# A change to a kernel

A Trainium2 kernel in raw Bass. Each change is traced through the code before it is run; then its result is given, and at the end why.

## The inputs

From the reference program:

~~~python
kernel_name = 'mk_adj_ffn_d2_adj_r2_1663c5'
~~~

The reference program's inputs, by name, type and shape:

~~~text
x: float32 [128, 64, 128]
adj: int32 [64, 64]
L0_gnn_w_qkv: float32 [128, 384]
L0_gnn_ln1_g: float32 [128]
L0_gnn_ln1_b: float32 [128]
L0_gnn_ln2_g: float32 [128]
L0_gnn_ln2_b: float32 [128]
L0_gnn_w1: float32 [128, 128]
L0_gnn_b1: float32 [128]
L0_gnn_w2: float32 [128, 128]
L0_gnn_b2: float32 [128]
L0_ffn_ln1_w: float32 [128]
L0_ffn_ln2_w: float32 [128]
L0_ffn_wq: float32 [128, 128]
L0_ffn_wk: float32 [64, 128]
L0_ffn_wv: float32 [64, 128]
L0_ffn_wo: float32 [128, 128]
L0_ffn_router_w: float32 [8, 128]
L0_ffn_w1: float32 [8, 341, 128]
L0_ffn_w2: float32 [8, 128, 341]
L0_ffn_w3: float32 [8, 341, 128]
L1_gnn_W1: float32 [128, 128]
L1_gnn_W2: float32 [128, 128]
L1_gnn_W3: float32 [128, 128]
L1_ffn_Wg: float32 [128, 8]
L1_ffn_bg: float32 [8]
L1_ffn_W1: float32 [8, 128, 512]
L1_ffn_b1: float32 [8, 512]
L1_ffn_W2: float32 [8, 512, 128]
L1_ffn_b2: float32 [8, 128]
~~~

## The kernel

This version passes the check below. Parts that the changes do not touch are left out, as marked.

~~~python
from collections import namedtuple
from contextlib import ExitStack
import concourse.bass as bass
from concourse import mybir
F32 = mybir.dt.float32
BF16 = mybir.dt.bfloat16
I32 = mybir.dt.int32
ALU = mybir.AluOpType
ACT = mybir.ActivationFunctionType
AX = mybir.AxisListType
FRAMES, NODES, C = 128, 64, 128
PAIRS = FRAMES // 2
PG = 4
GROUPS = PAIRS // PG
GT = PG * 128
PB = 2 * PG
EPS_LN = 1e-5
EPS_RMS = 1e-6
H0, D0 = 8, 16
H1, KV1, D1 = 4, 2, 32
NE = 8
HID1 = 341
HID2 = 512
TILE = 256
CAP = PAIRS * 128 + TILE
HALF = TILE // 2
FULL = 2 * PAIRS * 128 // TILE - 1
# ... lines 28 to 33 stand in the diff
SPARE = (2 * SPARE_FULL + TILES - FULL + 1) // 2
TRASH = (NE + SPARE) * TILE
CH1 = [(0, 128), (128, 128), (256, 85)]
CH2 = [(128 * i, 128) for i in range(4)]
TAKEN = []
class Signal:
    def __init__(self, sem, per):
        self.sem, self.per = sem, per
    def now(self, g, j=0):
        return self.sem, (g + 3) * self.per + (j + 1)
    def before(self, g, j=None, turns=1):
        return self.sem, (g + 3 - turns) * self.per + (self.per if j is None else j + 1)
def take_semaphore(ctx, nc, name):
    sem = ctx.enter_context(nc.semaphore(name))
    TAKEN.append(sem)
    return sem
# ... lines 50 to 61 left out
def open_signals(eng, signals):
    for s in signals:
        eng.sem_inc(s.sem, 3 * s.per)
def turns(eng, first, last, body):
    with eng.Fori(first, last) as g:
# ... lines 67 to 69 left out
def skewed(eng, step, first=2, ahead=2):
# ... lines 71 to 73 left out
    with eng.Fori(first // 2, end) as turn:
# ... lines 75 to 84 left out
def runs_batch(t):
    return not isinstance(t, int) or 0 <= t < GROUPS // 2
# ... lines 87 to 89 left out
def build(nc, A, out):
    TAKEN.clear()
    with ExitStack() as ctx:
        def sb(name, shape, dt=F32):
            return ctx.enter_context(nc.sbuf_tensor(name, shape, dt))
        x = sb("x", [128, PAIRS, C])
        ident = sb("ident", [128, 128])
# ... lines 97 to 105 left out
        nobody = sb("nobody", [128, TRASH // 128, ROW])
# ... lines 107 to 123 left out
        list1, list2 = [nc.dram_tensor(f"dispatch{i}", ((NE + 1) * CAP, ROW), F32, kind="Internal").ap() for i in (1, 2)]
# ... lines 125 to 151 left out
        c = dict(ident=ident, identb=identb, half=half, rev=rev, tri=tri, ones=ones, adj=adj, ids=ids, nobody=nobody,
# ... lines 153 to 155 left out
        T = Tables(ctx, nc)
        ahead = Ahead(ctx, nc, "ahead", max(A[n].shape[-1] for n in ("c_wall1", "c_wall2")))
        with ExitStack() as attention_ctx:
            sizes = dict(s=1024, pt=1024, v0=1088, v1=1088, y=GT, yT=GT, sq=GT, fT=GT)
            common = {n: attention_ctx.enter_context(nc.sbuf_tensor("common_" + n, [128, size], F32)) for n, size in sizes.items()}
# ... lines 161 to 169 left out
def norm_stats(dve, src, st, mv, ve, bn, agg, vs, g, eps, gate, waits=()):
# ... lines 171 to 177 left out
    for p in range(PG):
        dve.bn_aggr(mv[:, p, :], st[:, p, :]).then_inc(agg.sem, 1)
    dve.wait_ge(*agg.now(g, PG - 1))
    dve.tensor_scalar(ve[:, :], mv[:, :, 1], eps, None, ALU.add).then_inc(vs.sem, 1)
def phase_gnn0(nc, A, x, c, banks, behind, early, attention, common):
    ident, identb, half, maskb, adj, nobody = (c[n] for n in "ident identb half maskb adj nobody".split())
    with ExitStack() as ctx:
        def sb(name, shape, dt=F32):
            return ctx.enter_context(nc.sbuf_tensor("g0_" + name, shape, dt))
        def sig(name, per=1):
            return Signal(take_semaphore(ctx, nc, "g0_" + name), per)
# ... lines 189 to 196 left out
        mv0, mv1, mv2 = [sb(f"mv{i}", [128, PG, 2]) for i in range(3)]
        ve0, ve1, ve2 = [sb(f"ve{i}", [128, PG]) for i in range(3)]
        rs0 = [sb(f"rs0{i}", [128, PG]) for i in range(2)]
        rs1, rs2 = [sb(f"rs{i}", [128, PG]) for i in (1, 2)]
# ... lines 201 to 215 left out
        masks = take_semaphore(ctx, nc, "g0_masks")
        q_zero = take_semaphore(ctx, nc, "g0_q_zero")
        v_zero = take_semaphore(ctx, nc, "g0_v_zero")
# ... lines 219 to 246 left out
        bT, bQ0, bQ1, bF, bS0, bS1, bPT, bO = banks
        x_dram = early["x_dram"]
        with nc.Block() as block:
# ... lines 250 to 265 left out
            def _(act):
                act.dma_start(ident[:, :], A["c_ident"]).then_inc(early["first"], 16)
# ... lines 268 to 280 left out
        with nc.Block() as block:
# ... lines 282 to 291 left out
            def _(pe):
                xTv = xT[:, :].rearrange("c (p f n) -> c p f n", p=PG, f=2)
                def head_T(i):
# ... lines 295 to 300 left out
                    for p in range(PG):
                        ins = pe.transpose(bT[:, 128 * p:128 * p + 128], xn[i % 4][:, p, :], ident[:, :])
# ... lines 303 to 346 left out
                def probs_T(i, p):
# ... lines 348 to 351 left out
                    for hp in range(4):
                        ins = pe.transpose(bPT[:, 128 * hp:128 * hp + 128],
                                           s[:, p % 2, 2 * hp:2 * hp + 2, :].rearrange("p h m -> p (h m)"), ident[:, :])
                    ins.then_inc(pe_pt.sem, 1)
                def mix(i, p, b):
                    if not runs(i):
                        return
                    pe.wait_ge(*pt_ready.now(i, p))
                    pe.wait_ge(*v_ready.now(i, 1))
                    pe.wait_ge(*o_ready.now(i, p - 1))
                    w = 2 * (D0 + 1)
                    for hp in range(4):
                        for f in range(2):
                            ins = pe.matmul(bO[64 * f:64 * f + 64, w * hp:w * hp + w],
                                            pt[:, p % 2, hp, 64 * f:64 * f + 64],
                                            vs[b][:, 2 * p + f, hp, :, :].rearrange("m h d -> m (h d)"),
                                            start=(hp == 0), stop=True, skip_group_check=True)
                    ins.then_inc(pe_o.sem, 1)
                def ffn_T(i):
# ... lines 371 to 377 left out
                    for p in range(PG):
                        ins = pe.transpose(bT[:, 128 * p:128 * p + 128], y1[:, p, :], ident[:, :])
# ... lines 380 to 396 left out
                def step(g, b):
# ... lines 398 to 402 left out
                    mix(g, 0, b)
# ... lines 404 to 406 left out
                    mix(g, 1, b)
# ... lines 408 to 410 left out
                    mix(g, 2, b)
# ... lines 412 to 414 left out
                    mix(g, 3, b)
# ... lines 416 to 430 left out
            def _(act):
                def head_xT(i):
# ... lines 433 to 436 left out
                    act.activation(xT[:, :], bT[:, :], ACT.Copy).then_inc(xT_ready.sem, 1)
                def head_xn(i):
                    if not runs(i):
                        return
                    act.wait_ge(*off_ready.now(i))
                    if i > 3:
                        act.wait_ge(*t_ready.now(i - 4))
                    for p in range(PG):
                        act.activation(xn[i % 4][:, p, :], xp(i, p), ACT.Identity, bias=off[i % 2][:, p:p + 1],
                                       scale=rs0[i % 2][:, p:p + 1]).then_inc(xn_ready.sem, 1)
# ... lines 447 to 491 left out
                def ffn_T(i):
# ... lines 493 to 496 left out
                    act.activation(y1T[:, :], bT[:, :], ACT.Copy).then_inc(y1T_ready.sem, 1)
# ... lines 498 to 505 left out
                def step(g, b):
# ... lines 507 to 520 left out
                    head_xn(g + 2)
# ... lines 522 to 538 left out
            def _(dve):
# ... lines 540 to 565 left out
                def norm(i, p, b):
                    if not runs(i):
                        return
                    bv = bO[:, 0:H0 * (D0 + 1)].rearrange("n (h d) -> n h d", h=H0)
                    dve.wait_ge(*pe_o.now(i, p))
                    dve.wait_ge(*o_ready.now(i, p - 2))
                    dve.reciprocal(rc[:, p % 2, :], bv[:, :, D0]).then_inc(rc_ready.sem, 1)
                    dve.wait_ge(*rc_ready.now(i, p))
                    if p == 0:
                        dve.wait_ge(*y1m.before(i, turns=2))
                    m = rc[:, p % 2, :]
                    dve.tensor_tensor(ts[b][:, p, :].rearrange("n (h d) -> n h d", h=H0), bv[:, :, 0:D0],
                                      bass.AP(m.tensor, m.offset, [m.ap[0], [1, H0], [0, D0]]), ALU.mult)\
                       .then_inc(o_ready.sem, 1)
# ... lines 580 to 617 left out
                def step(g, b):
                    if g == -1:
                        dve.wait_ge(early["first"], 16 * 4)
                        dve.tensor_copy(identb[:, :], ident[:, :]).then_inc(masks, 1)
# ... lines 622 to 626 left out
                    norm(g - 1, 3, 1 - b)
# ... lines 628 to 630 left out
                    norm(g, 0, b)
# ... lines 632 to 634 left out
                    norm(g, 1, b)
# ... lines 636 to 638 left out
                    norm(g, 2, b)
# ... lines 640 to 642 left out
                def tail(part):
                    b = (GROUPS - 1) % 2
                    if part == 0:
                        norm(GROUPS - 1, PG - 1, b)
# ... lines 647 to 766 left out
class Routing:
    def __init__(self, ctx, nc, name, consts, state):
        def sb(n, shape, dt=F32):
            return ctx.enter_context(nc.sbuf_tensor(f"{name}_{n}", shape, dt))
        def sig(n, per=1):
            return Signal(take_semaphore(ctx, nc, f"{name}_{n}"), per)
        self.c, self.state = consts, state
        self.lg = sb("lg", [128, PB, NE])
        self.eq = sb("eq", [128, PB, NE])
        self.m = sb("m", [128, 2, PB])
        self.key = sb("key", [128, 2, PB])
        self.oh = sb("oh", [128, 2, PB, NE])
        self.both = sb("both", [128, PB, NE], BF16)
        self.d = sb("d", [128, PAIRS, NE + 1])
        self.z = sb("z", [128, PAIRS])
        self.rows = sb("rows", [128, PB + 1, NE])
        self.pick = sb("pick", [128, 2, PB, NE])
        self.posf = sb("posf", [128, 2, PB])
        self.pos = [sb(f"pos{i}", [128, 2, PB], I32) for i in range(2)]
        self.step = sig("step", 12)
        self.both_ready = sig("both_ready")
        self.d_ready = sig("d_ready", 2)
        self.e_ready = sig("e_ready")
        self.wstep = sig("wstep", 5)
        self.pstep = sig("pstep", 5)
        self.pe_logits = sig("pe_logits")
        self.pe_rank = sig("pe_rank")
        self.gate = sig("gate")
        self.landed = [take_semaphore(ctx, nc, f"{name}_landed{i}") for i in range(2)]
        self.dve_signals = [self.step, self.both_ready, self.d_ready, self.wstep, self.pstep]
        self.act_signals = [self.e_ready]
        self.pe_signals = [self.pe_logits, self.pe_rank]
        self.tagged = sig("tagged", 2)
        self.pool_signals = [self.tagged]
    def tensor_logits(self, pe, bank, flatT, wr, half):
        lo = NE * PG * half
        for p in range(PG):
            i = pe.matmul(bank[:, lo + NE * p:lo + NE * p + NE], flatT[:, 128 * p:128 * p + 128], wr[:, :],
                          start=(p == 0 and half == 0), stop=True, skip_group_check=True)
        i.then_inc(self.pe_logits.sem, 1)
    def tensor_rank(self, pe, t, bank):
        pe.wait_ge(*self.both_ready.now(t))
        pe.wait_ge(*self.step.now(t, 0))
        r = bank[:, 64:64 + NE * (PB + 1)]
        pe.matmul(r[:, 0:NE * PB], self.c["tri"][:, :], self.both[:, :, :].rearrange("t p e -> t (p e)"),
                  start=True, stop=False, skip_group_check=True)
        for q in range(PB):
            m = self.both[:, q, :]
            i = pe.matmul(r[:, NE * (q + 1):NE * (PB + 1)], self.c["ones"][:, :],
                          bass.AP(m.tensor, m.offset, [m.ap[0], [0, PB - q], [1, NE]]),
                          start=False, stop=(q == PB - 1), skip_group_check=True)
        i.then_inc(self.pe_rank.sem, 1)
    def vector_choose(self, dve, t, bank, with_z):
        c = self.c
        def over_e(ap):
            return bass.AP(ap.tensor, ap.offset, [ap.ap[0], [1, PB], [0, NE]])
        rev = bass.AP(c["rev"], 0, [c["rev"][:, :].ap[0], [0, PB], [1, NE]])
        s = self.step
        dve.wait_ge(*self.pe_logits.now(2 * t + 1))
        bv = bank[:, 0:NE * PB].rearrange("t (p e) -> t p e", p=PB)
        if self.state.get("bias") is not None:
            b = self.state["bias"]
            dve.tensor_tensor(self.lg[:, :, :], bv, bass.AP(b, 0, [b[:, :].ap[0], [0, PB], [1, NE]]), ALU.add)\
# ... lines 830 to 862 left out
        d = self.d[:, bass.ds(t * PB, PB), :]
# ... lines 864 to 893 left out
    def vector_rows(self, dve, t, bank):
        base = self.state["base"]
        s = self.pstep
        dve.wait_ge(*self.pe_rank.now(t))
        dve.wait_ge(*s.before(t))
        b = base[:, :]
        dve.tensor_tensor(self.rows[:, :, :], bank[:, 64:64 + NE * (PB + 1)].rearrange("t (p e) -> t p e", e=NE),
                          bass.AP(b.tensor, b.offset, [b.ap[0], [0, PB + 1], [1, NE]]), ALU.add).then_inc(s.sem, 1)
        dve.wait_ge(*s.now(t, 0))
        dve.tensor_copy(base[:, :], self.rows[:, PB, :]).then_inc(s.sem, 1)
        r = self.rows[:, 0:PB, :]
        dve.tensor_tensor(self.pick[:, :, :, :].rearrange("t k p e -> t k (p e)"),
                          self.oh[:, :, :, :].rearrange("t k p e -> t k (p e)"),
                          bass.AP(r.tensor, r.offset, [r.ap[0], [0, 2], [1, PB * NE]]), ALU.mult).then_inc(s.sem, 1)
        dve.wait_ge(*s.now(t, 2))
        dve.tensor_reduce(self.posf[:, :, :], self.pick[:, :, :, :], AX.X, ALU.add).then_inc(s.sem, 1)
        dve.wait_ge(*s.now(t, 3))
        self.wait_landed(dve, t - 2)
        dve.tensor_copy(self.pos[t % 2][:, :, :], self.posf[:, :, :]).then_inc(s.sem, 1)
    def wait_landed(self, eng, t):
        if t >= 0:
            eng.wait_ge(self.landed[t % 2], (t // 2 + 1) * (16 * 2 * PB))
    def pool_tag(self, pool, t, flat):
        pool.wait_ge(*self.tagged.before(t, turns=2))
        pool.wait_ge(*self.step.now(t, 4))
        pool.sem_inc(self.gate.sem, 1)
        pool.tensor_copy(flat[:, :, C], self.c["ids"][:, bass.ds(t * PB, PB)]).then_inc(self.tagged.sem, 1)
        pool.tensor_copy(flat[:, :, C + 1], self.key[:, 0, :]).then_inc(self.tagged.sem, 1)
    def pool_scatter(self, pool, t, first, last, flat, dest):
        pool.wait_ge(*self.pstep.now(t, 4))
        pool.wait_ge(*self.tagged.now(t, 1))
# ... lines 925 to 930 stand in the diff
        for t in range(GROUPS // 2 - 2, GROUPS // 2):
            self.wait_landed(pool, t)
class Tables:
    links = 28
    def __init__(self, ctx, nc):
        def sb(n, shape, dt=F32):
            return ctx.enter_context(nc.sbuf_tensor("tab_" + n, shape, dt))
        self.tail = sb("tail", [128, NE], I32)
        self.cneg = sb("cneg", [128, NE])
        self.ti, self.tj = sb("ti", [128, NE], I32), sb("tj", [128, NE], I32)
        self.tf, self.th = sb("tf", [128, NE]), sb("th", [128, NE])
        self.first, self.own = sb("first", [128, NE + 1]), sb("own", [128, NE + 1])
        self.step = sb("step", [128, 2, NE])
        self.left, self.cumleft = sb("left", [128, NE]), sb("cumleft", [128, NE])
        self.cm, self.cum = sb("cm", [128, NE, NE]), sb("cum", [128, NE])
        self.ge, self.go = sb("ge", [128, TILES, NE]), sb("go", [128, TILES, NE])
# ... lines 947 to 949 left out
    def signals(self, ctx, nc, name):
        self.chain, self.filled = [take_semaphore(ctx, nc, f"{name}_{n}") for n in ("chain", "filled")]
    def vector(self, dve, c, base, counted):
# ... lines 953 to 957 left out
        HPE = CAP // HALF
# ... lines 959 to 1008 left out
class Ahead:
    def __init__(self, ctx, nc, name, width):
        self.w = ctx.enter_context(nc.sbuf_tensor(f"{name}_w", [128, width], F32))
        self.xg = ctx.enter_context(nc.sbuf_tensor(f"{name}_xg", [128, 2, ROW], F32))
        self.probe = ctx.enter_context(nc.sbuf_tensor(f"{name}_probe", [128, 1], F32))
        self.loaded = {n: ctx.enter_context(nc.semaphore(f"{name}_{n}_loaded")) for n in ("m1", "m2")}
    def sync(self, sp, name, T, R, wall, rows_in):
        sp.wait_ge(T.chain, T.links)
        at = sp.value_load(T.table[0:1, 0, 0:1], min_val=0, max_val=(NE + 1) * (CAP // HALF) - 2)
# ... lines 1018 to 1021 left out
        sp.dma_start(self.xg[:, :, :], rows_in.rearrange("(a p) c -> a p c", p=HALF)[bass.ds(at, 2), :, :].rearrange("a p c -> p a c"))\
# ... lines 1023 to 1025 left out
def attention_parts(ctx, nc, W, x, vn, psum, banks, c, T, state, dest, early, later, common, ahead, wall):
    ident, identb, half = c["ident"], c["identb"], c["half"]
    def sb(name, shape, dt=F32):
        return ctx.enter_context(nc.sbuf_tensor("a1_" + name, shape, dt))
    def sig(name, per=1):
        return Signal(take_semaphore(ctx, nc, "a1_" + name), per)
# ... lines 1032 to 1036 left out
    st, mv = sb("st", [128, PG, 6]), sb("mv", [128, PG, 2])
# ... lines 1038 to 1055 left out
    flat = [common[n][:, 0:PB * ROW].rearrange("n (p c) -> n p c", p=PB) for n in ("v0", "v1")]
    fT = common["fT"]
    gate, act_gate = sig("gate"), sig("act_gate")
    setup = take_semaphore(ctx, nc, "a1_setup")
    R = Routing(ctx, nc, "a1r", c, state)
# ... lines 1061 to 1081 left out
    bT, bP0, bP1, bR, bS0, bS1, bO0, bO1 = banks
# ... lines 1083 to 1085 left out
    made = take_semaphore(ctx, nc, "a1_made")
# ... lines 1087 to 1115 left out
    def xt(i, p):
        return x[:, bass.ds(i * PG + p, 1), :].rearrange("p a c -> p (a c)")
# ... lines 1118 to 1121 left out
    def tensor(pe, free_S, tail):
        def head_T(i):
# ... lines 1124 to 1132 left out
            for p in range(PG):
                ins = pe.transpose(bT[:, 128 * p:128 * p + 128], h[:, p, :], ident[:, :])
# ... lines 1135 to 1147 left out
        def turned_T(i):
# ... lines 1149 to 1152 left out
            for n in range(2):
                for p in range(PG):
                    ins = pe.transpose(P_BANKS[n][:, 128 * p:128 * p + 128], r[:, p, n, :], ident[:, :])
# ... lines 1156 to 1175 left out
        def probs_T(i, u):
# ... lines 1177 to 1179 left out
            for n in range(4):
                ins = pe.transpose(S_BANKS[u][:, 128 * n:128 * n + 128],
                                   s[:, u, n, :, :].rearrange("n k m -> n (k m)"), ident[:, :])
            ins.then_inc(pe_pt.sem, 1)
        def mix(i, b):
            if not runs(i):
                return
            pe.wait_ge(*x2_ready.before(i))
            pe.wait_ge(*y_ready.before(i))
            w = KV1 * (D1 + 1)
            for u in range(2):
                pe.wait_ge(*pt_ready.now(i, u))
                for n in range(4):
                    fr = 4 * u + n
                    ins = pe.matmul(O_BANKS[fr % 2][:, w * (fr // 2):w * (fr // 2) + w], pt[:, fr, :],
                                    vs[b][:, fr, :, :].rearrange("m k d -> m (k d)"),
                                    start=(fr < 2), stop=True, skip_group_check=True)
            ins.then_inc(pe_o.sem, 1)
        def out_T(i):
# ... lines 1199 to 1205 left out
            for p in range(PG):
                ins = pe.transpose(bT[:, 128 * p:128 * p + 128], y[:, p, :, :, :].rearrange("n r k d -> n (r k d)"),
                                   ident[:, :])
# ... lines 1209 to 1217 left out
        def flat_T(i, b):
            if not runs(i):
                return
            if runs(i + 1):
                pe.wait_ge(*yT_ready.now(i + 1))
            pe.wait_ge(*flat_ready.now(i, PG - 1))
            for p in range(PG):
                ins = pe.transpose(bT[:, 128 * p:128 * p + 128], flat[b // 2][:, PG * (b % 2) + p, 0:C], ident[:, :])
            ins.then_inc(pe_fT.sem, 1)
        def logits(i, t, b):
# ... lines 1228 to 1232 left out
            R.tensor_logits(pe, bR, fT, wr, b % 2)
        def step(g, b, h):
# ... lines 1235 to 1239 left out
            if b % 2 == 0 and runs_batch(h - 2):
                R.tensor_rank(pe, h - 2, bR)
# ... lines 1242 to 1245 left out
            flat_T(g - 2, (b - 2) % 4)
# ... lines 1247 to 1252 left out
            mix(g, b % 2)
        return step
    def scalar(act, tail):
        def head_T(i):
# ... lines 1257 to 1263 left out
            act.activation(hT[:, :], bT[:, :], ACT.Copy).then_inc(hT_ready.sem, 1)
# ... lines 1265 to 1302 left out
        def out_T(i):
# ... lines 1304 to 1307 left out
            act.activation(yT[:, :], bT[:, :], ACT.Copy).then_inc(yT_ready.sem, 1)
# ... lines 1309 to 1325 left out
        def out_flat(i, t, b):
# ... lines 1327 to 1331 left out
            for p in range(PG):
                act.activation(flat[b // 2][:, PG * (b % 2) + p, 0:C], vt(i, p), ACT.Copy, scale=root[:, 2, p:p + 1]).then_inc(flat_ready.sem, 1)
        def flat_T(i):
            if not runs(i):
                return
            act.wait_ge(*pe_fT.now(i))
            act.wait_ge(*R.pe_logits.before(i))
            act.activation(fT[:, :], bT[:, :], ACT.Copy, scale=ln2w[:, 0:1]).then_inc(fT_ready.sem, 1)
        def step(g, b, h):
# ... lines 1341 to 1349 left out
            flat_T(g - 2)
# ... lines 1351 to 1359 left out
    def vector(dve, x_ready, tail):
        def head_stats(i):
            if not runs(i):
                return
            norm_stats(dve, lambda p: xt(i, p), st, mv, pin[:, 0, :], bn, part, vs_ready, i, EPS_LN, gate,
# ... lines 1365 to 1369 left out
        def head_vn(i):
# ... lines 1371 to 1373 left out
            for p in range(PG):
                dve.tensor_scalar(vt(i, p), xt(i, p), mv[:, p, 0:1], root[:, 0, p:p + 1],
# ... lines 1376 to 1417 left out
        def norm(i):
            if not runs(i):
                return
            ov = both_o[:, :, 0:2 * H1 * (D1 + 1)].rearrange("n f (h d) -> n f h d", d=D1 + 1)
            dve.wait_ge(*pe_o.now(i))
            dve.wait_ge(*y_ready.before(i))
            dve.reciprocal(rc[:, :, :], ov[:, :, :, D1]).then_inc(rc_ready.sem, 1)
            dve.wait_ge(*rc_ready.now(i))
            dve.wait_ge(*pe_yT.before(i))
            for f in range(2):
                for n in range(REP):
                    rows = slice(64 * n, 64 * n + 64)
                    m = rc[rows, f, :]
                    dve.tensor_tensor(y[64 * f:64 * f + 64, :, n, :, :],
                                      ov[rows, f, :, 0:D1].rearrange("n (p k) d -> n p k d", k=KV1),
                                      bass.AP(m.tensor, m.offset, [m.ap[0], [KV1, PG], [1, KV1], [0, D1]]), ALU.mult)\
                       .then_inc(y_ready.sem, 1)
# ... lines 1435 to 1447 left out
        def step(g, b, h):
# ... lines 1449 to 1456 left out
            if b % 2 == 0 and runs_batch(h - 2):
                R.vector_rows(dve, h - 2, bR)
# ... lines 1459 to 1464 left out
            if b % 2 == 1 and runs_batch(h - 1):
                R.vector_choose(dve, h - 1, bR, True)
# ... lines 1467 to 1469 left out
            norm(g)
            if g == 0:
                tail(4)
            out_ms(g - 1)
        return step
    def gpsimd(pool):
        def roots(g):
            if not runs_root(g):
                return
            lo, hi = (0 if runs(g + 2) else 2), (3 if runs(g - 2) else 2)
            if runs(g + 2):
                pool.wait_ge(*in_ready.now(g + 2))
                pool.wait_ge(*vn_ready.before(g + 2))
                pool.wait_ge(*h_ready.before(g + 2))
            if runs(g - 2):
                pool.wait_ge(*ms_ready.now(g - 2))
                pool.wait_ge(*flat_ready.before(g - 2))
# ... lines 1487 to 1499 stand in the diff
        act.activation(ahead.probe[:, :], ident[:, 0:1], ACT.Silu)
    def vector_end(dve):
        T.vector(dve, c, state["base"], R.pstep.now(GROUPS // 2 - 1, 4))
        R.vector_weights(dve, True)
    def gpsimd_end(pool):
        R.pool_tail(pool)
    def sync(sp):
        T.sync(sp, c, dest)
        ahead.sync(sp, "m1", T, R, wall, dest)
    return Parts(prepare_pool, prepare_dve, open_pool, open_dve, open_act, open_pe, tensor, scalar, scalar_end, vector,
                 vector_end, gpsimd, gpsimd_end, sync, hT_ready)
def phase_experts(nc, banks, c, T, state, rows_in, rows_out, wall, swiglu, name, x, late, scale, ahead):
    chunks = CH1 if swiglu else CH2
    HID = HID1 if swiglu else HID2
# ... lines 1514 to 1516 left out
    ident = c["ident"]
    with ExitStack() as ctx:
        def sb(n, shape, dt=F32):
            return ctx.enter_context(nc.sbuf_tensor(f"{name}_{n}", shape, dt))
        def sig(n, per=UN):
            return Signal(take_semaphore(ctx, nc, f"{name}_{n}"), per)
        def raw(n):
            return take_semaphore(ctx, nc, f"{name}_{n}")
        w = [ahead.w] + [sb(f"w{i}", [128, NW]) for i in range(1, UN)]
        xg = [ahead.xg] + [sb(f"xg{i}", [128, 2, ROW]) for i in range(1, UN)]
# ... lines 1527 to 1542 left out
        HPE = CAP // HALF
        bT, bY = banks[0], banks[7]
# ... lines 1545 to 1553 left out
        def sent(g, j):
            if not isinstance(g, int):
                return g * 32
            return sum(16 * halves(i, j) for i in range(g) if j < tiles_in(i))
        def here(eng, g, j):
            if j == 0 and isinstance(g, int) and g == 0:
                eng.wait_ge(ahead.loaded[name], 32)
            else:
                eng.wait_ge(loaded[j], g * 32 if j == 0 else (g + 1) * 32)
        with nc.Block() as block:
            @block.sync
            def _(sp):
                def read(g, j):
                    if j == 0 and isinstance(g, int) and g == 0:
                        return
                    at = sp.value_load(table[0:1, 0, bass.ds(g * UN + j, 1)], min_val=0, max_val=(NE + 1) * HPE - 2)
# ... lines 1570 to 1574 left out
                    sp.dma_start(xg[j][:, 0:n, :], list_halves[bass.ds(at, n), :, :].rearrange("a p c -> p a c")).then_inc(loaded[j], 16)
# ... lines 1576 to 1583 left out
            def _(pool):
                def body(g):
                    for j in range(tiles_in(g)):
# ... lines 1587 to 1589 left out
                        for t in range(halves(g, j)):
                            pool.indirect_dma_start(
                                out=rows_out, out_offset=bass.IndirectOffsetOnAxis(ap=dsti[j][:, t:t + 1], axis=0),
                                in_=yb[j][:, t, :], in_offset=None).then_inc(stored[j], 16)
# ... lines 1594 to 1596 left out
                for j in range(UN):
                    pool.wait_ge(stored[j], sent(TURNS, j))
            @block.tensor
            def _(pe):
                open_signals(pe, [pe_x, pe_up, pe_down])
                def x_T(g, j):
# ... lines 1603 to 1606 left out
                    for t in range(halves(g, j)):
                        i = pe.transpose(bT[:, 128 * t:128 * t + 128], xg[jj][:, t, 0:C], ident[:, :])
# ... lines 1609 to 1635 left out
                def body(g, first=False, last=False):
                    n = tiles_in(g)
                    for j in range(n):
                        up(g, j)
                        if not (last and j == n - 1):
# ... lines 1641 to 1646 left out
                for g in range(LIKE, TURNS):
                    body(g, last=g == TURNS - 1)
                down(TURNS - 1, LAST - 1)
            @block.scalar
            def _(act):
                open_signals(act, [xT_ready, act_done])
                def x_T(g, j):
# ... lines 1654 to 1656 left out
                    if scale is None:
                        act.activation(xT[j % 2][:, 0:rows], bT[:, 0:rows], ACT.Copy).then_inc(xT_ready.sem, 1)
                    else:
                        act.activation(xT[j % 2][:, 0:rows], bT[:, 0:rows], ACT.Copy, scale=scale[:, 0:1]).then_inc(xT_ready.sem, 1)
                def body(g, last=False):
                    n = tiles_in(g)
                    for j in range(n):
# ... lines 1664 to 1677 left out
                        if not (last and j == n - 1):
# ... lines 1679 to 1681 left out
                for g in range(LIKE, TURNS):
                    body(g, last=g == TURNS - 1)
            @block.vector
            def _(dve):
# ... lines 1686 to 1697 left out
                def late_add(g, j):
                    xt = x[:, bass.ds(g * UN + j, 1), :]
                    dve.tensor_tensor(xt, xt, late[:, bass.ds(g * UN + j, 1), :], ALU.add)
# ... lines 1701 to 1715 left out
                def where(g, j):
                    here(dve, g, j)
                    if not isinstance(g, int) or g > 0:
                        dve.wait_ge(stored[j], sent(g, j))
# ... lines 1720 to 1726 left out
                def stored_before(g, j):
                    gg = g - 1 if j < 0 else g
                    if not isinstance(gg, int) or gg > 0:
                        dve.wait_ge(stored[j % UN], sent(gg, j % UN))
# ... lines 1731 to 1738 left out
class Combine:
    def __init__(self, ctx, nc, name, state, rows, depth=2):
# ... lines 1741 to 1743 left out
        self.landed = [take_semaphore(ctx, nc, f"{name}_landed{i}") for i in range(depth)]
        self.mixed = Signal(take_semaphore(ctx, nc, f"{name}_mixed"), 2 * PG)
        self.gate = take_semaphore(ctx, nc, f"{name}_gate")
        self.dve_signals = [self.mixed]
    def fetch(self, eng, turn):
        for b in range(self.depth):
            g = turn * self.depth + b
            if not isinstance(turn, int) or turn > 0:
                eng.wait_ge(*self.mixed.before(g, turns=self.depth))
            eng.sem_inc(self.gate, 1)
            for k in range(2):
                eng.dma_start(self.ys[b][:, k, :, :], self.rows[:, k, bass.ds(g * PG, PG), :]).then_inc(self.landed[b], 16)
    def vector_mix(self, dve, g, b, x):
        w = self.state["w"]
        dve.wait_ge(self.landed[b], (g - b) * (32 // self.depth) + 32)
        for k in range(2):
            if k:
                dve.wait_ge(*self.mixed.now(g, PG - 1))
            for p in range(PG):
                xt = x[:, bass.ds(g * PG + p, 1), :].rearrange("p a c -> p (a c)")
                dve.scalar_tensor_tensor(out=xt, in0=self.ys[b][:, k, p, :], scalar=w[:, k, bass.ds(g * PG + p, 1)], in1=xt,
                                         op0=ALU.mult, op1=ALU.add).then_inc(self.mixed.sem, 1)
def phase_gnn1(nc, W, x, banks, c, T, state1, rows1, state2, dest, ahead, wall):
    ident, identb, half, adj = c["ident"], c["identb"], c["half"], c["adj"]
    with ExitStack() as ctx:
        def sb(name, shape, dt=F32):
            return ctx.enter_context(nc.sbuf_tensor("g1_" + name, shape, dt))
        def sig(name, per=1):
            return Signal(take_semaphore(ctx, nc, "g1_" + name), per)
        w1, w2, w3, wg, bg = (W[n] for n in "w1 w2 w3 wg bg".split())
        mask = sb("mask", [128, NODES], BF16)
        st, mv = sb("st", [128, 2, PG, 6]), sb("mv", [128, 2, PG, 2])
        ve, rs = sb("ve", [128, 2, PG]), sb("rs", [128, 2, PG])
        xn = sb("xn", [128, PG, C])
        xT = sb("xT", [128, GT])
        h1, h2 = sb("h1", [128, GT]), sb("h2", [128, GT])
        h3 = sb("h3", [128, PG, C + 1])
        e0 = sb("e0", [128, PG, NODES])
        e1 = sb("e1", [128, PG, NODES])
        mx = sb("mx", [128, PG])
        s = sb("s", [128, PG, NODES])
        pr = sb("pr", [128, PG, 2, NODES])
# ... lines 1786 to 1792 stand in the diff
        T.signals(ctx, nc, "g1t")
        M = Combine(ctx, nc, "g1c", state1, rows1)
        bn, part, vs = [sig("bn0", PG), sig("bn1", PG)], [sig("part0", PG), sig("part1", PG)], [sig("vs0"), sig("vs1")]
        xn_ready, h3_ready = sig("xn_ready", PG), sig("h3_ready")
        e_steps = sig("e_steps", 3)
        rc_ready, o_ready, x3_ready = sig("rc_ready", 2), sig("o_ready", PG), sig("x3_ready")
        flat_ready = sig("flat_ready", PG)
        gate = sig("gate")
        dve_signals = bn + part + vs + [xn_ready, e_steps, rc_ready, x3_ready, flat_ready]\
            + R.dve_signals + M.dve_signals
        xT_ready, h12_ready, p_ready, pt_ready, fT_ready = sig("xT_ready"), sig("h12_ready", 2), sig("p_ready", 2), sig("pt_ready"), sig("fT_ready")
        own_ready = sig("own_ready", 2)
        act_signals = [xT_ready, h12_ready, h3_ready, own_ready, p_ready, pt_ready, o_ready, fT_ready] + R.act_signals
# ... lines 1806 to 1809 left out
        bT, bH1, bH2, bH3, bE, bO0, bO1, bR = banks
# ... lines 1811 to 1830 left out
        def xt(i, p):
            return x[:, bass.ds(i * PG + p, 1), :].rearrange("p a c -> p (a c)")
        with nc.Block() as block:
            @block.tensor
            def _(pe):
                def head_T(i):
# ... lines 1837 to 1840 left out
                    for p in range(PG):
                        ins = pe.transpose(bT[:, 128 * p:128 * p + 128], xn[:, p, :], ident[:, :])
# ... lines 1843 to 1866 left out
                def probs_T(i):
                    if not runs(i):
                        return
                    pe.wait_ge(*o_ready.before(i))
                    pe.wait_ge(*p_ready.now(i, 1))
                    for p in range(PG):
                        ins = pe.transpose(bE[:, 128 * p:128 * p + 128], pr[:, p, :, :].rearrange("n f m -> n (f m)"), ident[:, :])
                    ins.then_inc(pe_pt.sem, 1)
                def mix(i):
                    if not runs(i):
                        return
                    pe.wait_ge(*o_ready.before(i))
                    pe.wait_ge(*pt_ready.now(i))
                    pe.wait_ge(*h3_ready.now(i))
                    for u, bank in enumerate([bO0, bO1]):
                        for n in range(2):
                            p = 2 * u + n
# ... lines 1884 to 1897 stand in the diff
                        return
                    pe.wait_ge(*fT_ready.now(i))
                    if b % 2 == 0:
                        pe.wait_ge(*R.pstep.before(t, 0))
                    R.tensor_logits(pe, bR, fT, wg, b % 2)
                def step(g, b, h):
# ... lines 1904 to 1914 stand in the diff
            def _(act):
                def head(i):
                    if not runs(i):
                        return
                    act.wait_ge(*pe_xT.now(i))
                    act.wait_ge(*pe_h.before(i))
                    act.activation(xT[:, :], bT[:, :], ACT.Copy).then_inc(xT_ready.sem, 1)
                    for n, (bank, h) in enumerate([(bH1, h1), (bH2, h2)]):
                        act.wait_ge(*pe_h.now(i, n))
                        act.wait_ge(*pe_e.before(i))
                        act.activation(h[:, :], bank[:, :], ACT.Copy).then_inc(h12_ready.sem, 1)
                def head_h3(i):
                    if not runs(i):
                        return
# ... lines 1929 to 1963 left out
                def flat_T(i):
                    if not runs(i):
                        return
                    act.wait_ge(*pe_fT.now(i))
                    act.wait_ge(*R.pe_logits.before(i))
                    act.activation(fT[:, :], bT[:, :], ACT.Copy).then_inc(fT_ready.sem, 1)
                def step(g, b, h):
# ... lines 1971 to 1974 left out
                    flat_T(g - 1)
# ... lines 1976 to 1979 left out
                act.activation(ahead.probe[:, :], ident[:, 0:1], ACT.Gelu)
            @block.vector
            def _(dve):
                def head_x(i, b):
                    if runs(i):
                        M.vector_mix(dve, i, b, x)
                def head_stats(i):
                    if not runs(i):
                        return
                    norm_stats(dve, lambda p: xt(i, p), st[:, 0, :, :], mv[:, 0, :, :], ve[:, 0, :], bn[0], part[0],
                               vs[0], i, EPS_LN, gate, [M.mixed.now(i, 2 * PG - 1), root_ready.before(i)])
                def head_xn(i):
                    if not runs(i):
                        return
                    dve.wait_ge(*root_ready.now(i))
                    dve.wait_ge(*pe_xT.before(i))
                    for p in range(PG):
                        dve.tensor_scalar(xn[:, p, :], xt(i, p), mv[:, 0, p, 0:1], rs[:, 0, p:p + 1],
                                          ALU.subtract, ALU.mult).then_inc(xn_ready.sem, 1)
# ... lines 1999 to 2012 left out
                def norm(i):
                    if not runs(i):
                        return
                    for u, bank in enumerate([bO0, bO1]):
                        dve.wait_ge(*pe_o.now(i, u))
                        ov = bank[:, 0:2 * (C + 1)].rearrange("n (p c) -> n p c", p=2)
                        dve.wait_ge(*o_ready.before(i))
                        dve.reciprocal(rc[:, 2 * u:2 * u + 2], ov[:, :, C]).then_inc(rc_ready.sem, 1)
                def residual(i):
                    if not runs(i):
                        return
                    dve.wait_ge(*o_ready.now(i, PG - 1))
                    xg = x[:, bass.ds(i * PG, PG), :]
                    dve.tensor_tensor(xg, xg, o[:, :, :], ALU.add).then_inc(x3_ready.sem, 1)
                def flat_stats(i):
                    if not runs(i):
# ... lines 2029 to 2053 stand in the diff
                T.vector(dve, c, state2["base"], R.pstep.now(GROUPS // 2 - 1, 4))
                R.vector_weights(dve, False)
            @block.gpsimd
            def _(pool):
                def roots(g):
                    lo, hi = (0 if runs(g + 2) else 1), (2 if runs(g - 1) else 1)
                    if lo >= hi:
                        return
                    if runs(g + 2):
                        pool.wait_ge(*vs[0].now(g + 2))
                        pool.wait_ge(*xn_ready.before(g + 2))
                    if runs(g - 1):
                        pool.wait_ge(*vs[1].now(g - 1))
                        pool.wait_ge(*flat_ready.before(g - 1))
                    pool.tensor_tensor(rs[:, lo:hi, :], ve[:, lo:hi, :], half[:, 0:PB].rearrange("t (k p) -> t k p", k=2)[:, lo:hi, :],
                                       ALU.pow).then_inc(root_ready.sem, 1)
# ... lines 2070 to 2081 stand in the diff
            def _(sp):
                turns(sp, 0, GROUPS // 2, lambda turn: M.fetch(sp, turn))
                T.sync(sp, c, dest)
                ahead.sync(sp, "m2", T, R, wall, dest)
        clear_taken(nc)
def phase_finish(nc, x, state, rows, out_dram):
    with ExitStack() as ctx:
        M = Combine(ctx, nc, "fin", state, rows, depth=DEPTH)
        stored = take_semaphore(ctx, nc, "fin_stored")
        with nc.Block() as block:
            @block.vector
            def _(dve):
                open_signals(dve, M.dve_signals)
        with nc.Block() as block:
# ... lines 2096 to 2166 left out
~~~

## The check

Each version is built for the chip and then run in the instruction-level simulator with its race detector on. The run must end, and the outputs must be finite and agree with the reference within bounds. A version can fail by a data race, a semaphore race, a deadlock, NaN or inf, wrong values, a read of memory that it has not written, or a refusal by the build. The simulator fills memory that was never written with NaN and refuses most reads of bytes that still belong to an earlier tile. The race detector takes semaphore waits and drains, with what follows from them, as order. Queue order serves between TensorE's matmuls and transposes, except in the row-tile case below; on another engine it does not order a compute instruction's write after an earlier compute instruction's read, whatever the distance. It also counts as data races, when nothing orders them, two engines on one PSUM bank and 32-partition quadrant, reads included; two matmuls from different row tiles of one tiling mode into one bank and quadrant; and two Pool instructions in which different Q7 cores both read or both write the same 16 partitions, the cores being counted from each operand's start partition. A wait on an engine's compute instruction covers its earlier compute instructions. Most reads of SBUF or PSUM bytes last written under another tensor's name are refused, padding included.

## Change 1, to the kernel above

~~~diff
--- before.py
+++ after.py
@@ -28,6 +28,7 @@
 TILES = FULL + (2 * PAIRS * 128 + NE * (HALF - 1)) // HALF - 2 * FULL
 UN = 4
 DEPTH = 8
+OUT = 3
 TOKENS = FRAMES * NODES
 ROW = C + 2
 SPARE_FULL = NE // 2 - 1
@@ -925,6 +926,10 @@
         pool.sem_inc(self.gate.sem, 1)
         for n in range(first, last):
             p, k = n // 2, n % 2
+            back = 2 * PB * t + n - OUT
+            if back >= 0:
+                b = back // (2 * PB)
+                pool.wait_ge(self.landed[b % 2], (b // 2 * 2 * PB + back % (2 * PB) + 1) * 16)
             pool.indirect_dma_start(out=dest, out_offset=bass.IndirectOffsetOnAxis(ap=self.pos[t % 2][:, k, p:p + 1], axis=0),
                                     in_=flat[:, p, :], in_offset=None).then_inc(self.landed[t % 2], 16)
     def pool_tail(self, pool):
@@ -1487,13 +1492,11 @@
             pool.tensor_tensor(root[:, lo:hi, :], pin[:, lo:hi, :], cube[:, lo:hi, :], ALU.pow).then_inc(root_ready.sem, 1)
         def step(g, b, h):
             roots(g)
-            if b % 2 == 0 and runs_batch(h - 3):
-                R.pool_scatter(pool, h - 3, 14, 16, flat[(h - 3) % 2], dest)
             if b % 2 == 0 and runs_batch(h - 2):
                 R.pool_tag(pool, h - 2, flat[h % 2])
                 R.pool_scatter(pool, h - 2, 0, 6, flat[h % 2], dest)
             if b % 2 == 1 and runs_batch(h - 2):
-                R.pool_scatter(pool, h - 2, 6, 14, flat[h % 2], dest)
+                R.pool_scatter(pool, h - 2, 6, 16, flat[h % 2], dest)
         return step
     def scalar_end(act):
         R.scalar_exp(act, True)
@@ -1786,7 +1789,7 @@
         pt = sb("pt", [128, PG, 128])
         rc = sb("rc", [128, PG])
         o = sb("o", [128, PG, C])
-        flat = [sb(f"flat{i}", [128, PB, ROW]) for i in range(2)]
+        flat = [sb(f"flat{i}", [128, PB, ROW]) for i in range(3)]
         fT = sb("fT", [128, GT])
         setup = take_semaphore(ctx, nc, "g1_setup")
         R = Routing(ctx, nc, "g1r", c, dict(state2, bias=bg))
@@ -1884,14 +1887,14 @@
                             ins = pe.matmul(bank[:, (C + 1) * n:(C + 1) * n + C + 1], pt[:, p, :], h3[:, p, :],
                                             start=(n == 0), stop=True, skip_group_check=True)
                         ins.then_inc(pe_o.sem, 1)
-                def flat_T(i, b):
+                def flat_T(i):
                     if not runs(i):
                         return
                     if runs(i + 2):
                         pe.wait_ge(*xT_ready.now(i + 2))
                     pe.wait_ge(*flat_ready.now(i, PG - 1))
                     for p in range(PG):
-                        ins = pe.transpose(bT[:, 128 * p:128 * p + 128], flat[b // 2][:, PG * (b % 2) + p, 0:C], ident[:, :])
+                        ins = pe.transpose(bT[:, 128 * p:128 * p + 128], flat[i // 2 % 3][:, PG * (i % 2) + p, 0:C], ident[:, :])
                     ins.then_inc(pe_fT.sem, 1)
                 def logits(i, t, b):
                     if not runs(i):
@@ -1904,11 +1907,14 @@
                     scores(g)
                     head_T(g + 1)
                     head_h(g + 1)
-                    if b % 2 == 1 and runs_batch(h - 1):
-                        R.tensor_rank(pe, h - 1, bR)
                     probs_T(g)
-                    flat_T(g - 1, (b - 1) % 4)
-                    mix(g)
+                    if b % 2 == 1:
+                        mix(g)
+                        if runs_batch(h - 1):
+                            R.tensor_rank(pe, h - 1, bR)
+                    flat_T(g - 1)
+                    if b % 2 == 0:
+                        mix(g)
                     logits(g - 1, h if b % 2 else h - 1, (b - 1) % 4)
                 in_pairs(step)
             @block.scalar
@@ -2029,25 +2035,31 @@
                         return
                     norm_stats(dve, lambda p: xt(i, p), st[:, 1, :, :], mv[:, 1, :, :], ve[:, 1, :], bn[1], part[1],
                                vs[1], i, EPS_LN, gate, [x3_ready.now(i)] + ([root_ready.now(i + 2)] if i > 0 else []))
-                def flat_norm(i, t, b):
+                def flat_norm(i, t):
                     if not runs(i):
                         return
                     dve.wait_ge(*root_ready.now(i + 3))
-                    R.wait_landed(dve, t - 2)
+                    R.wait_landed(dve, t - 3)
                     for p in range(PG):
-                        dve.tensor_scalar(flat[b // 2][:, PG * (b % 2) + p, 0:C], xt(i, p), mv[:, 1, p, 0:1], rs[:, 1, p:p + 1],
+                        dve.tensor_scalar(flat[t % 3][:, PG * (i % 2) + p, 0:C], xt(i, p), mv[:, 1, p, 0:1], rs[:, 1, p:p + 1],
                                           ALU.subtract, ALU.mult).then_inc(flat_ready.sem, 1)
                 def step(g, b, h):
                     flat_stats(g - 1)
-                    if b % 2 == 1 and runs_batch(h - 1):
-                        R.vector_choose(dve, h - 1, bR, False)
                     soft(g)
-                    if b % 2 == 1 and runs_batch(h - 1):
-                        R.vector_rows(dve, h - 1, bR)
-                    head_x(g + 3, 1 - b % 2)
-                    flat_norm(g - 1, h if b % 2 else h - 1, (b - 1) % 4)
-                    head_xn(g + 2)
-                    norm(g)
+                    if b % 2 == 1:
+                        if runs_batch(h - 1):
+                            R.vector_choose(dve, h - 1, bR, False)
+                        flat_norm(g - 1, h)
+                        norm(g)
+                        if runs_batch(h - 1):
+                            R.vector_rows(dve, h - 1, bR)
+                        head_x(g + 3, 1 - b % 2)
+                        head_xn(g + 2)
+                    else:
+                        head_x(g + 3, 1 - b % 2)
+                        flat_norm(g - 1, h - 1)
+                        head_xn(g + 2)
+                        norm(g)
                     head_stats(g + 3)
                     residual(g)
                 in_pairs(step)
@@ -2070,12 +2082,12 @@
                 def step(g, b, h):
                     roots(g)
                     if b % 2 == 1 and runs_batch(h - 2):
-                        R.pool_scatter(pool, h - 2, 14, 16, flat[h % 2], dest)
+                        R.pool_scatter(pool, h - 2, 14, 16, flat[(h - 2) % 3], dest)
                     if b % 2 == 1 and runs_batch(h - 1):
-                        R.pool_tag(pool, h - 1, flat[(h - 1) % 2])
-                        R.pool_scatter(pool, h - 1, 0, 6, flat[(h - 1) % 2], dest)
+                        R.pool_tag(pool, h - 1, flat[(h - 1) % 3])
+                        R.pool_scatter(pool, h - 1, 0, 6, flat[(h - 1) % 3], dest)
                     if b % 2 == 0 and runs_batch(h - 2):
-                        R.pool_scatter(pool, h - 2, 6, 14, flat[h % 2], dest)
+                        R.pool_scatter(pool, h - 2, 6, 14, flat[(h - 2) % 3], dest)
                 in_pairs(step)
                 R.pool_tail(pool)
             @block.sync
~~~

### Trace

**Step 1. The hunks in order.**
- `OUT = 3` is a new constant.
- `pool_scatter` gains, before each indirect DMA, a Pool wait on `landed[b % 2]` for the DMA issued three earlier.
- The attention `step` drops the scatter 14..16 of batch `h - 3`; the odd step now scatters 6..16 of batch `h - 2`.
- In `phase_gnn1`, `flat` grows from 2 to 3 tensors of [128, 8, 130] fp32.
- `flat_T` indexes `flat[i // 2 % 3]` and `PG * (i % 2) + p`.
- The PE step runs `mix` before `tensor_rank` and `flat_T` on odd steps (banks bO0, bO1, bR, bT).
- `flat_norm` uses `t % 3` and `wait_landed(t - 3)`; the DVE step is reordered.
- The Pool step in `phase_gnn1` passes slots modulo 3.

**Step 2. Arithmetic of the new wait.** GROUPS is 16, so there are 8 batches, and PB is 8, so there are 16 scatters per batch. For t=0: n=0..2 give negative `back` and no wait; n=3 gives back=0 and `landed[0] >= 16`; n=15 gives back=12 and `landed[0] >= 208`. For t=1: n=0 gives back=13 and `landed[0] >= 224`; n=3 gives `landed[1] >= 16`. For t=2, n=3: back=32, b=2, so `landed[0] >= (16+0+1)*16 = 272`. For t=7, n=15: back=124, b=7, so `landed[1] >= (48+12+1)*16 = 976`. Each value is reachable from DMAs already issued, and a DMA waits on no later Pool instruction, so these waits cannot hang Pool.

**Step 3. Which increments can meet that wait?** Every DMA of a batch ends in `.then_inc(self.landed[t % 2], 16)`, all on one semaphore. Take t=0. DMAs 0, 1 and 2 are issued with no wait between them. Then Pool executes `landed[0] >= 16`. Three DMAs are in flight, each worth 16, so the count 16 can come from DMA 0, from DMA 1, from DMA 2, or from a mixture of their per-engine increments.

Does issue from one Pool queue settle it? The Trainium skill's page "DMA: Bandwidth & Descriptors" says that the 16 engines finish independently and that two in-flight DMAs sharing one semaphore can let a wait for the earlier one pass through the later one's increments. It asks for one semaphore per in-flight slot. Queue order is therefore no closure.

A middle trip behaves alike: at t=2, n=8, back=37, the wait is `landed[0] >= 352`, with DMAs 0 to 7 of the batch issued after the last proved full count on `landed[0]`, 256. No earlier partial wait proves which DMA landed either. This matches a semaphore race: one wait, several increments that can satisfy it.

**Step 4. Were the old waits of this shape?** `wait_landed` asks for `(t // 2 + 1) * 256`, a whole batch. Before batch t+2 adds to the same semaphore, Pool waits `pstep.now(t + 2, 4)`, and DVE issues that increment only after `wait_landed(dve, t)`. At a full count all 16 outstanding increments are needed, so there is only one way to meet it. `stored[j]` and `Combine.landed[b]` also count everything outstanding in their slot. The partial count is new with this change, and it appears in both the attention phase and `phase_gnn1`, the attention phase first.

**Step 5. Does the partial wait guard any data?** `pos[t % 2]` and `flat` are rewritten behind `wait_landed`, at full counts. The throttle guards no bytes, so its early passing would not corrupt values. The finding is one for the semaphore detector, not a wrong result.

**Step 6. The attention Pool hunk.** For t=0, the even step with h=2 tags and scatters 0..6, and the odd steps with h=2 scatter 6..16. If a batch spans one even and one odd step, the sixteen are covered once. For t=7 the odd step with h=9 served 6..14 before and now serves 6..16. The slot is `flat[h % 2]`, equal to `flat[(h - 2) % 2]`, as before. This hunk is consistent.

**Step 7. Three `flat` slots.** At DVE step g=2t+1, `flat_norm(2t, t)` writes `flat[t % 3]` rows 0..3 after `wait_landed(t - 3)`. For t=3 that is `landed[0] >= 256`. Could batch 2's scatters, on the same semaphore, fill the count? They need `pstep.now(2, 4)`, from `vector_rows(2)`, which stands later in the same DVE step. So the count is batch 0 alone. The second call, `flat_norm(2t+1, t)`, finds the value already reached.

The PE reads of batch t-3 are earlier too: DVE waited `pe_logits` in `vector_choose(t - 3)`, and the logits follow `flat_T` through `fT`. The Pool tags write columns C and C+1 after `step.now(t, 4)`, which DVE issues in step 2t+3, after that landed wait. Indices agree: i=2t and 2t+1 give i//2=t, matching the scatter's `(h - 1) % 3` and `(h - 2) % 3`.

**Step 8. DVE and PE order for deadlock, odd g=2h+1.** DVE runs choose(h-1), `flat_norm(g-1)`, `norm(g)`, rows(h-1). PE runs `probs_T`, `mix(g)`, rank, `flat_T(g-1)`, logits. Choose needs the logits of g-2, issued in PE's step g-1. `flat_norm` needs `root_ready.now(g + 2)`, from Pool `roots(g)`, which needs `vs[1]` of g-1 from the start of the same DVE step. `norm` needs `mix(g)`; rank needs `both_ready` from choose; rows needs rank. No cycle appears among the printed lines.

`mix(g)` also needs `pt_ready.now(g)` from ACT, and ACT's `flat_T(g - 1)` waits on PE's later transpose. If ACT's probability copy stood after its `flat_T`, that would lock, but those ACT lines are left out and are not guessed at.

**Step 9. Bank bR and the same-engine hazards.** `logits` for even i waits `R.pstep.before(t, 0)`, so rows(h-1) has read bR before the clearing matmul. `rank` waits `both_ready`, after choose reads the logits. For `mv[:, 1]`, `flat_stats(g)` waits `x3_ready.now(g)`; `residual(g)` follows `flat_norm(g-1)` on DVE, so that read is covered. For `mv[:, 0]`, `bn_aggr` writes after `norm_stats` has issued the statistics behind `head_xn`; the gate between the two stands in lines left out.

**Step 10. Space and operands.** The third `flat` adds 8·130·4 = 4160 bytes per partition; the total cannot be formed. Operand kinds and shapes are unchanged.

**Step 11. Weighing.** The slot rotation and reordering hold on the printed lines. The ACT order and space remain unseen. The one definite fault is the partial-count wait, first met at the fourth scatter of attention's batch 0, where `landed[0] >= 16` can be met by any of three unordered DMAs. The forecast is a semaphore race; a pass would require the detector to treat Pool DMAs as completing in issue order.

Verdict before the run: it fails with a semaphore race (chance of passing: 24 in 100).

### Result

The version failed with a semaphore race.

~~~text
SemaphoreRace: Pool (I-9279) waits for semaphore $124 a1r_landed0 >= 16, which can be met by Pool (I-9270) (incremented it to 16) and also by Pool (I-9276) (incremented it to 48): on hardware the wait may pass after either.
~~~

## Trying a fix

Step 3 found it: Pool I-9279 waits for a1r_landed0 >= 16, which I-9270 (to 16) or I-9276 (to 48) can meet. The cap must count every outstanding scatter, as wait_landed does; draining in threes keeps the landed counts, which phase_gnn1 shares.

~~~diff
--- before.py
+++ after.py
@@ -927,6 +927,6 @@
         for n in range(first, last):
             p, k = n // 2, n % 2
-            back = 2 * PB * t + n - OUT
-            if back >= 0:
+            back = 2 * PB * t + n - 1
+            if n % OUT == 0 and back >= 0:
                 b = back // (2 * PB)
                 pool.wait_ge(self.landed[b % 2], (b // 2 * 2 * PB + back % (2 * PB) + 1) * 16)
~~~

At n = 3 the wait becomes landed[0] >= 48, the sum of all three scatters issued; later ones come after it. At n = 0 the previous batch is awaited at a multiple of 256, so at most OUT stay outstanding. DMAs need nothing from Pool afterwards, so no lock arises, and no semaphore or space is added. The remaining risk is a fault hidden behind the race: phase_gnn1's new order against left-out ACT lines, or the third flat. Chance of passing: 77 in 100.

The patched version passed the check.

The run confirms that the race is gone and that no second fault shows in the check; it was not made on a chip. The patch adds more order than needed: each group of three drains in full before the next scatter, and the sixteenth of a batch goes alone, so the overlap across groups is lost. "The cap must count every outstanding scatter" is too strong: one semaphore per slot would also do.

## Why change 1 failed

The rule is from the page "DMA: Bandwidth & Descriptors": a wait proves a DMA landed if no other DMA in flight can supply its count. Before the change Pool scattered with no throttle, and each whole-batch wait came before the semaphore's next batch. On a chip the early pass is real, but the printed code shows no harm from it; the waits before attention's `flat` is rewritten are left out.

The trace in hindsight. Step 3 decided it. Steps 4 and 5 rightly separated this partial count from the whole-batch counts and saw that it guards no bytes on the printed lines; for attention's `flat`, step 5 relied on left-out ones. Step 8 left the ACT order open, step 9 the gate between statistics, and step 10 the space total, all on left-out lines. The patched version keeps that reordering and the three `flat` tensors, so those doubts are settled for the check, though not for a chip.

To carry over. When a change adds a wait for one of several DMAs still in flight, check that every DMA it does not count but that increments the same semaphore is ordered after the wait or after the DMAs it counts; a count that other DMAs in flight can fill does not tell which landed.
